# A change to a kernel

A Trainium2 kernel in Tile. Each change is traced through the code before it is run; then its result is given, and at the end why.

## The inputs

From the reference program:

~~~python
kernel_name = 'mk_prb_d1_jaxref_r4_1b7da6'
~~~

The reference program's inputs, by name, type and shape:

~~~text
L0_attn_hidden_states: float32 [1, 2048, 1024]
L0_attn_in_proj_w: float32 [10304, 1024]
L0_attn_conv_weight: float32 [6144, 4]
L0_attn_conv_bias: float32 [6144]
L0_attn_dt_bias: float32 [64]
L0_attn_A_log: float32 [64]
L0_attn_D: float32 [64]
L0_attn_norm_weight: float32 [4096]
L0_attn_out_proj_w: float32 [1024, 4096]
L0_ffn_W_base: float32 [1024, 1024]
L0_ffn_b_base: float32 [1024]
L0_ffn_W_router: float32 [8, 1024]
L0_ffn_A: float32 [8, 16, 1024]
L0_ffn_B: float32 [8, 1024, 16]
~~~

## The kernel

This version passes the check below. Parts that the changes do not touch are left out, as marked.

~~~python
from contextlib import ExitStack
import concourse.bass as bass
import concourse.tile as tile
from concourse import mybir
from concourse.masks import make_identity
from concourse._compat import with_exitstack
F32 = mybir.dt.float32
AF = mybir.ActivationFunctionType
ALU = mybir.AluOpType
AX = mybir.AxisListType
L = 2048
DM = 1024
H = 64
HP = 64
G = 8
HG = H // G
INNER = H * HP
NCT = 48
KW = 4
NE = 8
RANK = 16
SCALING = 2.0
EPS = 1e-5
P = 128
TS = 1024
NS = L // TS
TB = 512
Q = 128
NQ = TB // Q
KT = DM // P
KH = KT // 2
NW = 12
PRE = 5
POST = 2
NSM = H + NE + NE * RANK
# ... lines 36 to 53 left out
):
    nc = tc.nc
    dram = ctx.enter_context(tc.tile_pool(name="dram", bufs=1, space=bass.MemoryType.DRAM))
    const = ctx.enter_context(tc.tile_pool(name="const", bufs=1))
    op = ctx.enter_context(tc.tile_pool(name="op", bufs=1))
    wp = ctx.enter_context(tc.tile_pool(name="wp", bufs=NW))
    ev = ctx.enter_context(tc.tile_pool(name="ev", bufs=4))
    sums = ctx.enter_context(tc.tile_pool(name="sums", bufs=1))
    ps_proj = ctx.enter_context(tc.tile_pool(name="ps_proj", bufs=4, space=bass.MemoryType.PSUM))
    ps_one = ctx.enter_context(tc.tile_pool(name="ps_one", bufs=1, space=bass.MemoryType.PSUM))
    scan_ctx = ExitStack()
    p1 = scan_ctx.enter_context(tc.tile_pool(name="p1", bufs=1))
    p2 = scan_ctx.enter_context(tc.tile_pool(name="p2", bufs=2))
    def mm(*args, **kw):
        tc.keep_in_program_order(nc.tensor.matmul(*args, **kw))
    def transpose(out, in_):
        tc.keep_in_program_order(nc.tensor.transpose(out, in_, ident))
    ones = const.tile([P, P], F32, name="ones")
    nc.vector.memset(ones, 1.0)
    ident = const.tile([P, P], F32, name="ident")
    make_identity(nc, ident)
    eps = const.tile([P, 1], F32, name="eps")
    nc.vector.memset(eps, EPS)
    x_view = xT.rearrange("(k p) l -> p k l", p=P)
    piece_of = {}
    def load_piece(s, i, tag, pool):
        t = pool.tile([P, KT, 2, Q], F32, tag=tag, name=f"piece_{s}_{i}")
        if s == 0:
            for h in range(2):
                nc.sync.dma_start(
                    t[:, 4 * h : 4 * h + 4].rearrange("p k n q -> p k (n q)"),
                    x_view[:, 4 * h : 4 * h + 4, i * 2 * Q : (i + 1) * 2 * Q],
                )
        else:
            for n in range(2):
                at = s * TS + n * TB + i * Q
                nc.sync.dma_start(t[:, :, n, :], x_view[:, :, at : at + Q])
        piece_of[s, i] = t
    load_piece(0, 0, "rawx", p1)
    load_piece(0, 1, "sg", p1)
    load_piece(0, 2, "xg", p2)
    load_piece(0, 3, "xg", p2)
    wsm = p1.tile([P, KT, NSM], F32, name="wsm")
    nc.sync.dma_start(wsm, w_small)
    dtb = p1.tile([P, H], F32, name="dtb")
    nc.sync.dma_start(dtb, dt_bias.to_broadcast([P, H]))
    na = p1.tile([P, H], F32, name="na")
    nc.sync.dma_start(na, a_log.to_broadcast([P, H]))
    cw = p1.tile([P, NCT, KW], F32, name="cw")
    nc.sync.dma_start(cw, conv_w)
    cb = p1.tile([P, NCT], F32, name="cb")
    nc.sync.dma_start(cb, conv_b)
    dsk = p1.tile([P, INNER // P], F32, name="dsk")
    nc.sync.dma_start(dsk, d_skip)
    nw = p1.tile([P, INNER // P], F32, name="nw")
    nc.sync.dma_start(nw, norm_w)
    bb = const.tile([P, KT], F32, name="bb")
    nc.sync.dma_start(bb, b_base)
    ops_of = {}
    def op_tile(j, name):
        return op.tile([P, KH, TB], F32, tag=f"op{j}", name=name)
    ops_of["x", 0] = [op_tile(j, f"op_{j}_0") for j in range(7)]
    xop_d = [dram.tile([P, KH, TB], F32, tag=f"xop_{j}", name=f"xop_{j}") for j in range(7)]
    def load_ops(s):
        ops = [None] * 7
        for j in (0, 5, 4, 1, 6, 2, 3):
            ops[j] = op_tile(j, f"op_{j}_{s}")
            nc.sync.dma_start(ops[j], xop_d[j])
        ops_of["x", s] = ops
    def normal(part, by, alu, out=None):
        nc.vector.tensor_tensor(
            part if out is None else out, part,
            by.unsqueeze(1).to_broadcast([P, part.shape[1], 2 * Q]), alu,
        )
    def ln_first(i):
        flat = piece_of[0, i].rearrange("p k n q -> p k (n q)")
        bank = ("aux", "y", "e", "st")[i]
        ps = ps_one.tile([P, 2 * Q], F32, tag=bank, name=f"ps_mean_0_{i}")
        for k in range(KT):
            mm(ps, ones, flat[:, k, :], start=(k == 0), stop=(k == KT - 1))
        mean = p2.tile([P, 2 * Q], F32, tag="state", name=f"mean_0_{i}")
        nc.scalar.activation(mean, ps, AF.Copy, scale=1.0 / DM)
        sqs = []
        for h in range(2):
            normal(flat[:, 4 * h : 4 * h + 4, :], mean, ALU.subtract)
            for k in (4 * h, 4 * h + 2):
                sq = ev.tile([P, 2, 2 * Q], F32, tag="ev", name=f"lsq_0_{i}_{k}")
                nc.scalar.activation(sq, flat[:, k : k + 2, :], AF.Square)
                sqs.append(sq)
        yield
        ps = ps_one.tile([P, 2 * Q], F32, tag=bank, name=f"ps_var_0_{i}")
        for k in range(KT):
            mm(ps, ones, sqs[k // 2][:, k % 2, :], start=(k == 0), stop=(k == KT - 1))
        std = p1.tile([P, 2 * Q], F32, tag="xdd", name=f"std_0_{i}")
        nc.scalar.activation(std, ps, AF.Sqrt, bias=eps, scale=1.0 / DM)
        nc.vector.reciprocal(std, std)
        cols = slice((i % 2) * 2 * Q, (i % 2 + 1) * 2 * Q)
        for h, j in enumerate((0, 1) if i < 2 else (6, 2)):
            normal(flat[:, 4 * h : 4 * h + 4, :], std, ALU.mult, ops_of["x", 0][j][:, :, cols])
        yield
    def first_sums():
        b11, b21, b22, t4, t1, t2, b12 = ops_of["x", 0]
        nc.vector.tensor_tensor(t1, b12, b11, ALU.subtract)
        nc.vector.tensor_tensor(t2, b22, t1, ALU.subtract)
        nc.vector.tensor_tensor(t4, b21, t2, ALU.subtract)
        yield
        nc.vector.tensor_tensor(b12, b22, b12, ALU.subtract)
        yield
    def ln_next(s, i):
        t = piece_of[s, i]
        flat = t.rearrange("p k n q -> p k (n q)")
        def pairs_sum(parts):
            a, b = parts[0], parts[2]
            nc.vector.tensor_tensor(a, a, parts[1], ALU.add)
            nc.vector.tensor_tensor(b, b, parts[3], ALU.add)
            nc.vector.tensor_tensor(a, a, b, ALU.add)
            return a
        def over_channels(of, name):
            ps = ps_one.tile([P, 2 * Q], F32, tag="aux", name=f"ps_{name}_{s}_{i}")
            for k in range(2):
                mm(ps, ones, of[:, k, :], start=(k == 0), stop=(k == 1))
            return ps
        a, b = (
            ev.tile([P, 2, 2 * Q], F32, tag="ev", name=f"half_{s}_{i}_{j}") for j in range(2)
        )
        nc.vector.tensor_tensor(a, flat[:, 0:2, :], flat[:, 2:4, :], ALU.add)
        nc.vector.tensor_tensor(b, flat[:, 4:6, :], flat[:, 6:8, :], ALU.add)
        nc.vector.tensor_tensor(a, a, b, ALU.add)
        yield
        ps = over_channels(a, "mean")
        mean = p2.tile([P, 2 * Q], F32, tag="lnst", name=f"mean_{s}_{i}")
        nc.scalar.activation(mean, ps, AF.Copy, scale=1.0 / DM)
        yield
        sqs = []
        for h in range(2):
            normal(flat[:, 4 * h : 4 * h + 4, :], mean, ALU.subtract)
            for k in (4 * h, 4 * h + 2):
                sq = ev.tile([P, 2, 2 * Q], F32, tag="ev", name=f"lsq_{s}_{i}_{k}")
                nc.scalar.activation(sq, flat[:, k : k + 2, :], AF.Square)
                sqs.append(sq)
        sq = pairs_sum(sqs)
        yield
        ps = over_channels(sq, "var")
        std = p2.tile([P, 2 * Q], F32, tag="lnst", name=f"std_{s}_{i}")
        nc.scalar.activation(std, ps, AF.Sqrt, bias=eps, scale=1.0 / DM)
        nc.vector.reciprocal(std, std)
        for h in range(2):
            normal(flat[:, 4 * h : 4 * h + 4, :], std, ALU.mult)
        yield
        b11, b12 = t[:, 0:KH, 0, :], t[:, 0:KH, 1, :]
        b21, b22 = t[:, KH:KT, 0, :], t[:, KH:KT, 1, :]
        cols = slice(i * Q, (i + 1) * Q)
        t4, t1, t2, t3 = (
            ev.tile([P, KH, Q], F32, tag="ev", name=f"t_{s}_{i}_{j}") for j in range(4)
        )
        nc.vector.tensor_tensor(t1, b12, b11, ALU.subtract)
        nc.vector.tensor_tensor(t2, b22, t1, ALU.subtract)
        nc.vector.tensor_tensor(t4, b21, t2, ALU.subtract)
        nc.vector.tensor_tensor(t3, b22, b12, ALU.subtract)
        for j, src in enumerate((b11, b21, b22, t4, t1, t2, t3)):
            nc.sync.dma_start(xop_d[j][:, :, cols], src)
        yield
    dt_of, tot_of, decay_d = {}, {}, {}
    hw_d = dram.tile([P, L], F32, tag="hw_d", name="hw_d")
    def small_mm(ps, x_of):
        for k in range(KT):
            mm(ps, x_of(k), wsm[:, k, :], start=(k == 0), stop=(k == KT - 1))
    def small(s, i, chunks, sm, home):
        if s not in dt_of:
            dt_of[s] = p2.tile([P, 2 * NQ, H], F32, tag="dt", name=f"dt_{s}")
            tot_of[s] = p2.tile([P, 2 * NQ, H], F32, tag="tot", name=f"tot_{s}")
        nch = sm.shape[1]
        n = f"{s}_{i}"
        def tile(what, shape):
            pool, tag = home[what]
            return pool.tile(shape, F32, tag=tag, name=f"{what}_{n}")
        dt, u, u2, po = (tile(w, [P, nch, H]) for w in ("dtp", "u", "u2", "po"))
        nc.vector.tensor_tensor(
            dt, sm[:, :, 0:H], dtb.unsqueeze(1).to_broadcast([P, nch, H]), ALU.add
        )
        nc.vector.scalar_tensor_tensor(u, dt, -1.0, dt, ALU.mult, ALU.max)
        nc.scalar.activation(u, u, AF.Exp, scale=-1.0)
        nc.vector.tensor_scalar(dt, dt, 0.0, None, ALU.max)
        nc.vector.tensor_scalar(u2, u, 2.0, None, ALU.add)
        nc.vector.reciprocal(u2, u2)
        nc.vector.tensor_tensor(u, u, u2, ALU.mult)
        nc.vector.tensor_tensor(u2, u, u, ALU.mult)
        nc.vector.tensor_scalar(po, u2, 1.0 / 19.0, None, ALU.mult)
        for k in range(8, 0, -1):
            nc.vector.scalar_tensor_tensor(po, po, 1.0 / (2 * k + 1), u2, ALU.add, ALU.mult)
        nc.vector.scalar_tensor_tensor(po, po, 1.0, u, ALU.add, ALU.mult)
        dts = dt_of[s][:, chunks, :]
        nc.vector.scalar_tensor_tensor(dts, po, 2.0, dt, ALU.mult, ALU.add)
        at, ex = tile("at", [P, nch, H]), tile("ex", [P, nch, H])
        nc.vector.tensor_tensor(at, dts, na.unsqueeze(1).to_broadcast([P, nch, H]), ALU.mult)
        nc.scalar.activation(ex, at, AF.Exp)
        yield
        ps = ps_one.tile([P, nch, H], F32, tag="st", name=f"ps_tot_{n}")
        mm(
            ps.rearrange("p c h -> p (c h)"), ones, at.rearrange("p c h -> p (c h)"),
            start=True, stop=True,
# ... lines 255 to 257 left out
        for c0 in range(0, nch, NQ):
            m = min(NQ, nch - c0)
            ps = ps_one.tile([H, m, Q], F32, tag="aux", name=f"ps_da_{n}_{c0}")
# ... lines 261 to 269 left out
        da_d = dram.tile([nch, H, Q], F32, tag=f"da_d_{n}", name=f"da_d_{n}")
        nc.sync.dma_start(da_d.rearrange("c h t -> h c t"), da)
        run_d = dram.tile([nch, H, Q], F32, tag=f"run_d_{n}", name=f"run_d_{n}")
        nc.sync.dma_start(run_d.rearrange("c h t -> h c t"), run)
        for c, of in enumerate(range(2 * NQ)[chunks]):
# ... lines 275 to 278 left out
        def best(src, name):
            m = p1.tile([P, nch, 1], F32, tag=f"m_{name}", name=f"m_{name}_{n}")
            nc.vector.tensor_reduce(m, src, AX.X, ALU.max)
            oh = p1.tile([P, nch, NE], F32, tag=f"oh_{name}", name=f"oh_{name}_{n}")
            nc.vector.tensor_tensor(oh, src, m.to_broadcast([P, nch, NE]), ALU.is_equal)
            nc.vector.tensor_tensor(oh, oh, rank_b, ALU.mult)
            f = p1.tile([P, nch, 1], F32, tag="first", name=f"first_{name}_{n}")
            nc.vector.tensor_reduce(f, oh, AX.X, ALU.max)
            nc.vector.tensor_tensor(oh, oh, f.to_broadcast([P, nch, NE]), ALU.is_equal)
            return m, oh
        m1, oh1 = best(lg, "a")
        rest = p1.tile([P, nch, NE], F32, tag="rest", name=f"rest_{n}")
# ... lines 291 to 308 left out
        for c0 in range(0, nch, NQ):
            m = min(NQ, nch - c0)
            ps = ps_one.tile([P, m, Q], F32, tag="aux", name=f"ps_hw_{n}_{c0}")
# ... lines 312 to 318 left out
    def left_operands(key, quarters, fresh):
        q11, q12, q21, q22 = quarters
        t = {}
        def load(what, src):
            t[what] = wp.tile([P, KH, P], F32, tag="w", name=f"{what}_{key}")
            nc.sync.dma_start(t[what], src)
        def add(what, x, y, alu):
            t[what] = wp.tile([P, KH, P], F32, tag="w", name=f"{what}_{key}")
            nc.gpsimd.tensor_tensor(t[what], t[x], t[y], alu)
            d = dram.tile([P, KH, P], F32, tag=f"{what}_{key}", name=f"{what}_{key}_d")
            nc.sync.dma_start(d, t[what])
            kept[key, what] = d
# ... lines 331 to 347 left out
    def pair(key, name, quarters, ops, quarter, fresh, early=None):
        t = left_operands(key, quarters, fresh)
        ws = [t[i] for i in ("a11", "a12", "s4", "a22", "s1", "s2", "s3")]
        if early:
            early()
        yield
        ops = ops()
        pa, px, py = (
            ps_proj.tile([P, TB], F32, tag="proj", name=f"ps_{t}_{name}") for t in "axy"
        )
        def product(ps, i, first):
            for k in range(KH):
                mm(
                    ps, ws[i - 1][:, k, :], ops[i - 1][:, k, :],
                    start=(first and k == 0), stop=(k == KH - 1), skip_group_check=True,
                )
        def tmp(t):
            return sums.tile([P, TB], F32, tag=f"sum_{t}", name=f"{t}_{name}")
        product(pa, 1, True)
        s1 = tmp("s1")
        nc.scalar.copy(s1, pa)
        yield
        product(px, 6, True)
        s16 = tmp("s16")
        nc.vector.tensor_tensor(s16, px, s1, ALU.add)
        yield
        product(py, 5, True)
        s15 = tmp("s15")
        nc.vector.tensor_tensor(s15, py, s1, ALU.add)
        yield
        product(pa, 2, False)
        quarter(0, 0, pa, None)
        yield
        product(px, 7, False)
        quarter(1, 1, px, s15)
        yield
        product(py, 3, False)
        quarter(0, 1, py, s16)
        yield
        product(px, 4, False)
        quarter(1, 0, px, s1)
        yield
    def plain_pair(key, name, quarters, ops, quarter):
# ... lines 391 to 393 left out
        b11, b21, b22, _, _, _, b12 = ops()
        for n, (lo, hi) in enumerate(((b11, b21), (b12, b22))):
            for m in range(2):
                ps = ps_proj.tile([P, TB], F32, tag="proj", name=f"ps_p_{name}")
# ... lines 398 to 405 left out
    def stored(to, first_tile, s, func):
        def quarter(m, n, ps, add):
            e = ev.tile([P, TB], F32, tag="ev", name="ev")
            if add is None:
                nc.scalar.activation(e, ps, func)
            else:
                nc.vector.tensor_tensor(e, ps, add, ALU.add)
                if func != AF.Copy:
                    nc.scalar.activation(e, e, func)
            at = s * TS + n * TB
            nc.sync.dma_start(to[:, first_tile + m, at : at + TB], e)
        return quarter
    raw_d = [dram.tile([P, 6, L], F32, tag=f"raw_{g}", name=f"raw_{g}") for g in range(G)]
    gate_d = [dram.tile([P, 4, L], F32, tag=f"gate_{g}", name=f"gate_{g}") for g in range(G)]
    y_d = [dram.tile([P, 4, L], F32, tag=f"y_{g}", name=f"y_{g}") for g in range(G)]
    base_d = dram.tile([P, KT, L], F32, tag="base", name="base_d")
    first_d = dram.tile([P, KT, L], F32, tag="first", name="first_d")
    def halves(w0, w1):
        return w0[:, 0:KH, :], w0[:, KH:KT, :], w1[:, 0:KH, :], w1[:, KH:KT, :]
    def out_quarters(kb, dp):
        w0, w1 = w_out[2 * kb, dp], w_out[2 * kb + 1, dp]
        return w0[:, 0], w1[:, 0], w0[:, 1], w1[:, 1]
    def ahead(pairs):
        prev = None
        for p in pairs:
            next(p)
            if prev is not None:
                yield from prev
            prev = p
        yield from prev
# ... lines 436 to 460 left out
        for dp in range(4):
# ... lines 462 to 465 left out
    def kb_ops(s, kb, pool, tag):
        b = [[None] * 2 for _ in range(2)]
        for k, n, j in ((0, 0, 0), (0, 1, 6), (1, 1, 2), (1, 0, 1)):
            b[k][n] = pool.tile([P, KH, TB], F32, tag=f"{tag}{j}", name=f"yop_{s}_{kb}_{j}")
            at = s * TS + n * TB
            nc.sync.dma_start(b[k][n], y_d[2 * kb + k][:, :, at : at + TB])
        t1, t2, t4 = (
            pool.tile([P, KH, TB], F32, tag=f"{tag}{j}", name=f"yop_{s}_{kb}_{j}")
            for j in (4, 5, 3)
        )
        nc.vector.tensor_tensor(t1, b[0][1], b[0][0], ALU.subtract)
        nc.vector.tensor_tensor(t2, b[1][1], t1, ALU.subtract)
        nc.vector.tensor_tensor(b[0][1], b[1][1], b[0][1], ALU.subtract)
        nc.vector.tensor_tensor(t4, b[1][0], t2, ALU.subtract)
        ops_of[s, kb] = [b[0][0], b[1][0], b[1][1], t4, t1, t2, b[0][1]]
    N_IN = NS * (5 * G + 4) + 4
    stream = ahead(in_pairs())
    done = 0
    def products(n, side):
        nonlocal done
        left = list(side)
        for i in range(n):
            next(stream)
            done += 1
            take = -(-len(left) // (n - i))
            for step in left[:take]:
                step()
            left = left[take:]
        for step in left:
            step()
    def steps(gen, n):
        return [lambda: next(gen, None) for _ in range(n)]
    xbc_of = {}
    raw_of = {}
    def load_raw(s, g, half):
        n = f"{s}_{g}_{half}"
        rx = p1.tile([P, 4, TB + KW - 1], F32, tag="rawx", name=f"rawx_{n}")
        rb = p1.tile([P, 2, TB + KW - 1], F32, tag="rawb", name=f"rawb_{n}")
        at = s * TS + half * TB
        if at == 0:
            nc.vector.memset(rx[:, :, 0 : KW - 1], 0.0)
            nc.vector.memset(rb[:, :, 0 : KW - 1], 0.0)
            nc.sync.dma_start(rb[:, :, KW - 1 :], raw_d[g][:, 4:6, 0:TB])
            nc.sync.dma_start(rx[:, :, KW - 1 :], raw_d[g][:, 0:4, 0:TB])
        else:
            src = raw_d[g][:, :, at - KW + 1 : at + TB]
            nc.sync.dma_start(rb, src[:, 4:6])
            nc.sync.dma_start(rx, src[:, 0:4])
        raw_of[s, g, half] = rx, rb
    def conv(s, g, half):
        rx, rb = raw_of.pop((s, g, half))
        n = f"{s}_{g}_{half}"
        xg = p2.tile([P, 4, TB], F32, tag="xg", name=f"xg_{n}")
        bc = p2.tile([P, 2, TB], F32, tag="bc", name=f"bc_{n}")
        xbc_of[s, g, half] = xg, bc
        for dst, raw, tis in (
            (bc, rb, (32 + g, 40 + g)), (xg, rx, [4 * g + j for j in range(4)]),
        ):
            for i, ti in enumerate(tis):
                nc.scalar.activation(
                    dst[:, i, :], raw[:, i, 0:TB], AF.Identity,
                    bias=cb[:, ti : ti + 1], scale=cw[:, ti, 0:1],
                )
            for i, ti in enumerate(tis):
                for k in range(1, KW):
                    nc.vector.scalar_tensor_tensor(
                        dst[:, i, :], raw[:, i, k : k + TB], cw[:, ti, k : k + 1],
                        dst[:, i, :], ALU.mult, ALU.add,
                    )
                if i % 2:
                    two = dst[:, i - 1 : i + 1, :]
                    nc.scalar.activation(two, two, AF.Silu)
                yield
    mid_of = {}
    decay_of = {}
    def load_decays(s, g, half, c):
        da_d, run_d = decay_d[s, half * NQ + c]
        n = f"{s}_{g}_{half}_{c}"
        dab = p2.tile([P, HG * Q], F32, tag="dab", name=f"dab_{n}")
        nc.sync.dma_start(
            dab,
            da_d[g * HG : (g + 1) * HG, :].rearrange("h t -> (h t)").unsqueeze(0)
            .to_broadcast([P, HG * Q]),
        )
        ecp = p2.tile([P, 4, Q], F32, tag="ecp", name=f"ecp_{n}")
        runs = run_d[g * HG : (g + 1) * HG, :].rearrange("(j a) t -> a j t", a=2)
        for a in range(2):
            nc.sync.dma_start(
                ecp[a * HP : (a + 1) * HP],
                runs[a].unsqueeze(0).to_broadcast([HP, 4, Q]),
            )
        decay_of[s, g, half, c] = dab.rearrange("p (h t) -> p h t", t=Q), ecp
    def scan_a(s, g, half, c):
        key = s, g, half, c
        n = f"{s}_{g}_{half}_{c}"
        dab, ecp = decay_of.pop(key)
        hs = slice(g * HG, (g + 1) * HG)
        cs = slice(c * Q, (c + 1) * Q)
        es = p1.tile([P, HG, Q], F32, tag="es", name=f"es_{n}")
        nc.vector.tensor_tensor_scan(
            es.rearrange("p h t -> p (h t)"), dab.rearrange("p h t -> p (h t)"), here, 0.0,
            ALU.mult, ALU.add,
        )
        yield
        xg, bc = xbc_of[s, g, half]
        psm = ps_one.tile([P, 2, Q], F32, tag="aux", name=f"ps_cb_{n}")
        mm(psm[:, 0, :], bc[:, 0, cs], bc[:, 1, cs], start=True, stop=True)
        transpose(psm[:, 1, :], bc[:, 0, cs])
        cbm = p2.tile([P, Q], F32, tag="cbm", name=f"cbm_{n}")
        nc.scalar.copy(cbm, psm[:, 0, :])
        bt = p2.tile([P, Q], F32, tag="bt", name=f"bt_{n}")
        nc.scalar.copy(bt, psm[:, 1, :])
        ms = dab
        nc.vector.tensor_tensor(
            ms, es, cbm.unsqueeze(1).to_broadcast([P, HG, Q]), ALU.mult
        )
        yield
        pst = ps_one.tile([P, 4, Q], F32, tag="aux", name=f"ps_xt_{n}")
        for j in range(4):
            transpose(pst[:, j, :], xg[:, j, cs])
        xdt = p2.tile([P, HG, HP], F32, tag="xdt", name=f"xdt_{n}")
        nc.vector.tensor_tensor(
            xdt, pst.rearrange("p j (a q) -> p (j a) q", q=HP),
            dt_of[s][:, half * NQ + c, hs].unsqueeze(2).to_broadcast([P, HG, HP]), ALU.mult,
        )
        xdd = p1.tile([P, HG, HP], F32, tag="xdd", name=f"xdd_{n}")
        nc.gpsimd.tensor_tensor(
            xdd, xdt, es[:, :, Q - 1 : Q].to_broadcast([P, HG, HP]), ALU.mult
        )
        mid_of[key] = ms, ecp, bt, xdt, xdd
        yield
    y_of = {}
    state_of = {}
    def scan_b(s, g, half, c):
        xg, bc = xbc_of[s, g, half]
        ms, ecp, bt, xdt, xdd = mid_of.pop((s, g, half, c))
        n = f"{s}_{g}_{half}_{c}"
        hs = slice(g * HG, (g + 1) * HG)
        cs = slice(c * Q, (c + 1) * Q)
        begins, ends = half == 0 and c == 0, half == 1 and c == NQ - 1
        first = s == 0 and begins
        last = s == NS - 1 and ends
        if c == 0:
            y_of[s, g, half] = p1.tile([P, 4, TB], F32, tag="y", name=f"y_{n}")
        if begins:
            state_of[g] = p2.tile([P, HG * HP], F32, tag="state", name=f"state_{s}_{g}")
# ... lines 612 to 615 left out
        psy = ps_one.tile([P, 4, Q], F32, tag="y", name=f"ps_y_{n}")
        pse = None if first else ps_one.tile([P, 4, Q], F32, tag="e", name=f"ps_e_{n}")
        for h in range(HG):
            a, j = h % 2, h // 2
            o = slice(a * HP, (a + 1) * HP)
            mm(psy[o, j, :], xdt[:, h, :], ms[:, h, :], start=True, stop=True)
        if not first:
            for h in range(HG):
                a, j = h % 2, h // 2
                o = slice(a * HP, (a + 1) * HP)
                mm(
                    pse[o, j, :], sv[:, h * HP : (h + 1) * HP], bc[:, 1, cs],
                    start=True, stop=True,
                )
        if first:
            nc.vector.tensor_copy(y[:, :, cs], psy)
        else:
            nc.vector.tensor_tensor(ecp, ecp, pse, ALU.mult)
            nc.vector.tensor_tensor(y[:, :, cs], ecp, psy, ALU.add)
        if last:
            return
        pss = ps_one.tile([P, HG * HP], F32, tag="st", name=f"ps_st_{n}")
        mm(pss, bt, xdd.rearrange("p h q -> p (h q)"), start=True, stop=True)
        if first:
            nc.scalar.copy(sv, pss)
        else:
            s3 = sv.rearrange("p (h q) -> p h q", q=HP)
            nc.gpsimd.tensor_tensor(
                s3, s3,
                tot_of[s][:, half * NQ + c, hs].unsqueeze(2).to_broadcast([P, HG, HP]),
                ALU.mult,
            )
            nc.vector.tensor_tensor(sv, sv, pss, ALU.add)
        if ends:
            kept["state", g] = dram.tile([P, HG * HP], F32, tag=f"st_{g}", name=f"st_{g}")
            nc.sync.dma_start(kept["state", g], sv)
    sg_of = {}
    def load_gate(s, g, half):
        sg = p1.tile([P, 4, TB], F32, tag="sg", name=f"sg_{s}_{g}_{half}")
        at = s * TS + half * TB
        nc.sync.dma_start(sg, gate_d[g][:, :, at : at + TB])
        sg_of[s, g, half] = sg
    norm_of = {}
    def norm_squares(s, g, half):
        y, xg = y_of[s, g, half], xbc_of[s, g, half][0]
        for j in range(4):
            nc.vector.scalar_tensor_tensor(
                xg[:, j, :], xg[:, j, :], dsk[:, 4 * g + j : 4 * g + j + 1], y[:, j, :],
                ALU.mult, ALU.add,
            )
            if j % 2:
# ... lines 667 to 671 left out
    def norm_mean(s, g, half):
        y = y_of[s, g, half]
        ps = ps_one.tile([P, TB], F32, tag="aux", name=f"ps_nv_{s}_{g}_{half}")
        mm(ps, ones, y[:, 0, :], start=True, stop=True)
        std = p1.tile([P, TB], F32, tag="rms", name=f"rms_{s}_{g}_{half}")
        nc.scalar.activation(std, ps, AF.Sqrt, bias=eps, scale=1.0 / (4 * P))
        norm_of[s, g, half] = std
    def norm_gate(s, g, half):
        xg, std = xbc_of[s, g, half][0], norm_of[s, g, half]
        nc.vector.reciprocal(std, std)
        yield
        nc.vector.tensor_tensor(xg, xg, sg_of[s, g, half], ALU.mult)
        yield
        for j in range(4):
            nc.vector.scalar_tensor_tensor(
                xg[:, j, :], xg[:, j, :], nw[:, 4 * g + j : 4 * g + j + 1], std,
                ALU.mult, ALU.mult,
            )
            if j % 2:
                at = s * TS + half * TB
                nc.sync.dma_start(
                    y_d[g][:, j - 1 : j + 1, at : at + TB], xg[:, j - 1 : j + 1, :]
                )
                yield
    here = p1.tile([P, HG * Q], F32, name="here")
    for h in range(HG):
        nc.gpsimd.tensor_copy(here[:, h * Q : (h + 1) * Q], ident)
    zero = p1.tile([H, Q], F32, name="zero")
    nc.gpsimd.memset(zero, 0.0)
    rank = p1.tile([P, NE], F32, name="rank")
    for e in range(NE):
        nc.gpsimd.memset(rank[:, e : e + 1], float(NE - e))
    nc.scalar.activation(na, na, AF.Exp)
    nc.vector.tensor_scalar(na, na, -1.0, None, ALU.mult)
    lns = [ln_first(i) for i in range(NQ)]
    sm0 = p1.tile([P, 2 * NQ, NSM], F32, tag="y", name="sm_0")
    def small_first(i):
        for c in range(2 * i, 2 * i + 2):
            ps = ps_one.tile(
                [P, NSM], F32, tag=("y", "e", "st", "aux")[c % 4], name=f"ps_sm_0_{c}"
            )
            lo, hi = (0, 1) if i < 2 else (6, 2)
            cols = slice((c % NQ) * Q, (c % NQ + 1) * Q)
            small_mm(ps, lambda k: ops_of["x", 0][hi if k >= KH else lo][:, k % KH, cols])
            nc.scalar.copy(sm0[:, c, :], ps)
    next(lns[0])
    next(lns[1])
    next(lns[0])
    next(lns[2])
    next(lns[1])
    small_first(0)
    next(lns[3])
    next(lns[2])
    small_first(1)
    next(stream)
    next(lns[3])
    next(stream)
    small_first(2)
    small_first(3)
    op_sums = first_sums()
    next(op_sums)
    next(stream)
    next(stream)
    next(op_sums)
    home = {
        "dtp": (p2, "xdt"), "u": (p2, "ecp"), "u2": (p2, "ecp"), "po": (p2, "xdt"),
        "at": (p2, "ecp"), "ex": (p1, "xdd"), "da": (p1, "es"), "run": (p2, "dab"),
        "hw": (p2, "bc"),
    }
    later = small(0, 0, slice(0, 2 * NQ), sm0, home)
    next(later)
    blank = [lambda: None]
    one = lambda: next(later, None)
    products(14, blank * 7 + [one, one, one] + blank * 2 + [one] + blank)
    blocks = [(s, g, h) for s in range(NS) for g in range(G) for h in range(2)]
    load_raw(*blocks[0])
    load_decays(*blocks[0], 0)
    products(14, steps(conv(*blocks[0]), 7))
    load_decays(*blocks[0], 1)
    for _ in scan_a(*blocks[0], 0):
        pass
    done = 7 * PRE
    n_slots = len(blocks) * NQ
    total = 7 * (N_IN - POST)
    slot = 0
    first_of_last = n_slots - 3 * NQ
    plan = [
        (0, 7 * PRE), (n_slots // 2 - NQ, 7 * (5 * G + 4 + 3) + 2),
        (first_of_last, 7 * (NS * 5 * G + 4 - 2) + 2), (n_slots, total),
    ]
    def target(slot):
        for (s0, p0), (s1, p1_) in zip(plan, plan[1:]):
            if slot <= s1:
                return p0 + (p1_ - p0) * (slot - s0) // (s1 - s0)
    home = {w: (p1, w) for w in ("dtp", "u", "u2", "po", "at", "ex", "da", "run")}
    home["hw"] = p1, "da"
    ln = rest = iter(())
    for b, blk in enumerate(blocks):
        s, g, half = blk
        prev = blocks[b - 1] if b else None
        nxt = blocks[b + 1] if b + 1 < len(blocks) else None
        this = (1, g - 2) if s == 0 and 2 <= g < 2 + NQ else None
        piece, after = (this, None) if half == 0 else (None, this)
        for c in range(NQ):
            slot += 1
            n = target(slot) - done
            follow = (*blk, c + 1) if c + 1 < NQ else (*nxt, 0) if nxt else None
            second = (*blk, c + 2) if c + 2 < NQ else (*nxt, c + 2 - NQ) if nxt else None
            side = []
            if c == 0 and after:
                next(ln)
            if c == 1 and after:
                next(ln)
            if c == (1 if after else 0) and nxt:
                side += [lambda: load_raw(*nxt)]
            if c in (1, 2) and nxt:
                if c == 1:
                    conv_steps = conv(*nxt)
                side += steps(conv_steps, 4)
            if c == 2:
                side += [lambda: load_gate(*blk)]
            if c == 3 and piece:
                load_piece(*piece, "rawx", p1)
                ln = ln_next(*piece)
            if c == 1 and after:
                sm = p1.tile([P, 2, NSM], F32, tag="sm", name=f"sm_{after[0]}_{after[1]}")
                ps = ps_one.tile([P, 2, NSM], F32, tag="aux", name=f"ps_sm_{after[1]}")
                for h in range(2):
                    small_mm(ps[:, h, :], lambda k: piece_of[after][:, k, h, :])
                nc.scalar.copy(sm, ps)
                rest = small(*after, slice(after[1], 2 * NQ, NQ), sm, home)
                side += steps(rest, 1)
            if c in (2, 3) and after:
                next(rest)
                side += steps(rest, 2)
            a = scan_a(*follow) if follow else iter(())
            parts = [side[i * len(side) // n : (i + 1) * len(side) // n] for i in range(n)]
            products(1, parts[0])
            if c == 0 and prev:
                norm_mean(*prev)
            scan_b(*blk, c)
            if second:
                load_decays(*second)
            next(a, None)
            if c == 0 and prev:
                out = norm_gate(*prev)
                parts[1:4] = [[*p, lambda: next(out, None)] for p in parts[1:4]]
                parts[3] += [lambda: next(out, None)] * 2
            if c == NQ - 1:
                sq = norm_squares(*blk)
                parts[1] += steps(sq, 2)
                parts[2] += steps(sq, 1)
            products(1, parts[1])
            if c == 0 and after:
                next(ln)
            products(1, parts[2])
            next(a, None)
            products(1, parts[3])
            next(a, None)
            if c == NQ - 1 and piece:
                next(ln)
            for i in range(4, n):
                products(1, parts[i])
            if c == NQ - 1 and piece:
                next(ln)
    norm_mean(*blocks[-1])
    for _ in norm_gate(*blocks[-1]):
        pass
    for _ in stream:
        pass
    scan_ctx.close()
    oo = ctx.enter_context(tc.tile_pool(name="oo", bufs=1))
    po = ctx.enter_context(tc.tile_pool(name="po", bufs=2))
    pacc = ctx.enter_context(tc.tile_pool(name="pacc", bufs=9))
    acc_of = {}
    hw_of = {}
    def load_acc(s, dp):
        cols = slice(s * TS, (s + 1) * TS)
        if dp == 0:
            hw_of[s] = oo.tile([P, TS], F32, tag="hwT", name=f"hwT_{s}")
            nc.sync.dma_start(hw_of[s], hw_d[:, cols])
        lob = po.tile([P, 2, P], F32, tag="lob", name=f"lob_{s}_{dp}")
        nc.sync.dma_start(
            lob, lora_b[:, 2 * dp * P : (2 * dp + 2) * P].rearrange("p (m o) -> p m o", m=2)
        )
        accs = []
        for m in range(2):
            d = 2 * dp + m
            acc = pacc.tile([P, TS], F32, tag="acc", name=f"acc_{s}_{d}")
            accs.append(acc)
            nc.sync.dma_start(acc, x_view[:, d, cols])
            for src in (base_d, first_d)[: 2 - s]:
                part = po.tile([P, TS], F32, tag="part", name=f"part_{s}_{d}")
                nc.sync.dma_start(part, src[:, d, cols])
                nc.vector.tensor_tensor(acc, acc, part, ALU.add)
        acc_of[s, dp] = accs, lob
    def add_lora(s, dp):
        accs, lob = acc_of[s, dp]
        for m in range(2):
            d = 2 * dp + m
            for n in range(2):
                bank = ("y", "e", "st", "aux")[2 * m + n]
                ps = ps_one.tile([P, TB], F32, tag=bank, name=f"ps_lora_{s}_{d}_{n}")
                half = slice(n * TB, (n + 1) * TB)
                mm(ps, lob[:, m, :], hw_of[s][:, half], start=True, stop=True)
                nc.vector.scalar_tensor_tensor(
                    accs[m][:, half], ps, bb[:, d : d + 1], accs[m][:, half],
                    ALU.add, ALU.add,
                )
    todo = [(s, kb) for s in range(NS) for kb in range(G // 2) if (s, kb) != (0, 0)]
    def out_pairs():
        for i, (s, kb) in enumerate(todo):
            if i == 0:
                kb_ops(s, kb, oo, "yo")
            begins = i == 0 or todo[i - 1][0] != s
            for dp in range(4):
                def quarter(m, n, ps, add, s=s, kb=kb, dp=dp, begins=begins):
                    if begins and m + n == 0:
                        add_lora(s, dp)
                    to = acc_of[s, dp][0][m][:, n * TB : (n + 1) * TB]
                    nc.vector.tensor_tensor(to, to, ps, ALU.add)
                    if add is not None:
                        nc.vector.tensor_tensor(to, to, add, ALU.add)
                    if kb == G // 2 - 1:
                        at = s * TS + n * TB
                        row = (2 * dp + m) * P
                        nc.sync.dma_start(outT[row : row + P, at : at + TB], to)
                if dp == 1 and i + 1 < len(todo):
                    kb_ops(*todo[i + 1], *((op, "op") if i % 2 == 0 else (oo, "yo")))
                yield pair(
                    f"o{kb}_{dp}", f"o_{s}_{kb}_{dp}", out_quarters(kb, dp),
                    lambda s=s, kb=kb: ops_of[s, kb],
                    quarter, s == 0,
                    (lambda s=s, dp=dp: load_acc(s, dp)) if begins else None,
                )
    for _ in ahead(out_pairs()):
        pass
def kernel(**inputs):
    import numpy as np
    import concourse.bacc as bacc
    from concourse.bass_utils import run_bass_kernel_spmd
    v = {k.split("_", 2)[2] if k.startswith("L0_attn_") else k[3:]: np.asarray(a) for k, a in inputs.items()}
    def out_major(w):
        o, i = w.shape
        return w.reshape(o // P, P, i // P, P).transpose(0, 3, 2, 1)
    w_in = v["in_proj_w"]
    n_big = INNER + NCT * P
    small = np.concatenate(
        [w_in[n_big:], v["ffn_W_router"], v["ffn_A"].reshape(NE * RANK, DM)], axis=0
    )
    arrays = {
        "xT": v["hidden_states"][0].T,
        "w_in": out_major(w_in[:n_big]),
        "w_small": small.reshape(NSM, KT, P).transpose(2, 1, 0),
        "conv_w": v["conv_weight"].reshape(NCT, P, KW).transpose(1, 0, 2),
        "conv_b": v["conv_bias"].reshape(NCT, P).T,
        "dt_bias": v["dt_bias"].reshape(1, H),
        "a_log": v["A_log"].reshape(1, H),
        "d_skip": np.repeat(v["D"], HP).reshape(INNER // P, P).T,
        "norm_w": v["norm_weight"].reshape(INNER // P, P).T,
        "w_out": v["out_proj_w"].reshape(4, 2, P, G, 4, P).transpose(3, 0, 5, 1, 4, 2),
        "w_base": out_major(v["ffn_W_base"]),
        "b_base": v["ffn_b_base"].reshape(KT, P).T,
        "lora_b": v["ffn_B"].transpose(0, 2, 1).reshape(NE * RANK, DM),
    }
    arrays = {f"in_{k}_dram": np.ascontiguousarray(a) for k, a in arrays.items()}
    nc = bacc.Bacc("TRN2", target_bir_lowering=False, num_devices=1)
    args = [
        nc.dram_tensor(k, a.shape, mybir.dt.from_np(a.dtype), kind="ExternalInput").ap()
        for k, a in arrays.items()
    ]
    args.append(nc.dram_tensor("out_0_dram", (DM, L), F32, kind="ExternalOutput").ap())
    with tile.TileContext(nc) as tc:
        mamba_lora_kernel(tc, *args)
    r = run_bass_kernel_spmd(nc, [arrays], core_ids=[0])
    return np.ascontiguousarray(np.asarray(r.results[0]["out_0_dram"]).T)[None]
~~~

## The check

Each version is built for the chip and then run in the instruction-level simulator with its race detector on. The run must end, and the outputs must be finite and agree with the reference within bounds. A version can fail by a data race, a semaphore race, a deadlock, NaN or inf, wrong values, a read of memory that it has not written, or a refusal by the build. The simulator fills memory that was never written with NaN and refuses most reads of bytes that still belong to an earlier tile. Tile gives a tile its slot at its first write; tiles of one tag take their slots in the order in which the code first writes them, while other ready work may be reordered; a deadlock over slots is found when the kernel is built. The race detector takes semaphore waits and drains, with what follows from them, as order. Queue order serves between TensorE's matmuls and transposes, except in the row-tile case below; on another engine it does not order a compute instruction's write after an earlier compute instruction's read, whatever the distance. It also counts as data races, when nothing orders them, two engines on one PSUM bank and 32-partition quadrant, reads included; two matmuls from different row tiles of one tiling mode into one bank and quadrant; and two Pool instructions in which different Q7 cores both read or both write the same 16 partitions, the cores being counted from each operand's start partition. A wait on an engine's compute instruction covers its earlier compute instructions. Most reads of SBUF or PSUM bytes last written under another tensor's name are refused, padding included.

## Change 1, to the kernel above

~~~diff
--- before.py
+++ after.py
@@ -125,12 +125,33 @@
             part if out is None else out, part,
             by.unsqueeze(1).to_broadcast([P, part.shape[1], 2 * Q]), alu,
         )
+    def pairs_sum(parts):
+        a, b = parts[0], parts[2]
+        nc.vector.tensor_tensor(a, a, parts[1], ALU.add)
+        nc.vector.tensor_tensor(b, b, parts[3], ALU.add)
+        nc.vector.tensor_tensor(a, a, b, ALU.add)
+        return [a[:, 0, :], a[:, 1, :]]
+    def halved(flat, name):
+        a, b = (
+            ev.tile([P, 2, 2 * Q], F32, tag="ev", name=f"half_{name}_{j}") for j in range(2)
+        )
+        nc.vector.tensor_tensor(a, flat[:, 0:2, :], flat[:, 2:4, :], ALU.add)
+        nc.vector.tensor_tensor(b, flat[:, 4:6, :], flat[:, 6:8, :], ALU.add)
+        nc.vector.tensor_tensor(a, a, b, ALU.add)
+        return [a[:, 0, :], a[:, 1, :]]
+    def over_channels(of, bank, name):
+        ps = ps_one.tile([P, 2 * Q], F32, tag=bank, name=f"ps_{name}")
+        for k, part in enumerate(of):
+            mm(ps, ones, part, start=(k == 0), stop=(k == len(of) - 1))
+        return ps
     def ln_first(i):
         flat = piece_of[0, i].rearrange("p k n q -> p k (n q)")
         bank = ("aux", "y", "e", "st")[i]
-        ps = ps_one.tile([P, 2 * Q], F32, tag=bank, name=f"ps_mean_0_{i}")
-        for k in range(KT):
-            mm(ps, ones, flat[:, k, :], start=(k == 0), stop=(k == KT - 1))
+        if i < 2:
+            of = [flat[:, k, :] for k in range(KT)]
+        else:
+            of = halved(flat, f"0_{i}")
+        ps = over_channels(of, bank, f"mean_0_{i}")
         mean = p2.tile([P, 2 * Q], F32, tag="state", name=f"mean_0_{i}")
         nc.scalar.activation(mean, ps, AF.Copy, scale=1.0 / DM)
         sqs = []
@@ -140,10 +161,12 @@
                 sq = ev.tile([P, 2, 2 * Q], F32, tag="ev", name=f"lsq_0_{i}_{k}")
                 nc.scalar.activation(sq, flat[:, k : k + 2, :], AF.Square)
                 sqs.append(sq)
-        yield
-        ps = ps_one.tile([P, 2 * Q], F32, tag=bank, name=f"ps_var_0_{i}")
-        for k in range(KT):
-            mm(ps, ones, sqs[k // 2][:, k % 2, :], start=(k == 0), stop=(k == KT - 1))
+        if i < 2:
+            of = [sqs[k // 2][:, k % 2, :] for k in range(KT)]
+        else:
+            of = pairs_sum(sqs)
+        yield
+        ps = over_channels(of, bank, f"var_0_{i}")
         std = p1.tile([P, 2 * Q], F32, tag="xdd", name=f"std_0_{i}")
         nc.scalar.activation(std, ps, AF.Sqrt, bias=eps, scale=1.0 / DM)
         nc.vector.reciprocal(std, std)
@@ -162,25 +185,9 @@
     def ln_next(s, i):
         t = piece_of[s, i]
         flat = t.rearrange("p k n q -> p k (n q)")
-        def pairs_sum(parts):
-            a, b = parts[0], parts[2]
-            nc.vector.tensor_tensor(a, a, parts[1], ALU.add)
-            nc.vector.tensor_tensor(b, b, parts[3], ALU.add)
-            nc.vector.tensor_tensor(a, a, b, ALU.add)
-            return a
-        def over_channels(of, name):
-            ps = ps_one.tile([P, 2 * Q], F32, tag="aux", name=f"ps_{name}_{s}_{i}")
-            for k in range(2):
-                mm(ps, ones, of[:, k, :], start=(k == 0), stop=(k == 1))
-            return ps
-        a, b = (
-            ev.tile([P, 2, 2 * Q], F32, tag="ev", name=f"half_{s}_{i}_{j}") for j in range(2)
-        )
-        nc.vector.tensor_tensor(a, flat[:, 0:2, :], flat[:, 2:4, :], ALU.add)
-        nc.vector.tensor_tensor(b, flat[:, 4:6, :], flat[:, 6:8, :], ALU.add)
-        nc.vector.tensor_tensor(a, a, b, ALU.add)
-        yield
-        ps = over_channels(a, "mean")
+        of = halved(flat, f"{s}_{i}")
+        yield
+        ps = over_channels(of, "st", f"mean_{s}_{i}")
         mean = p2.tile([P, 2 * Q], F32, tag="lnst", name=f"mean_{s}_{i}")
         nc.scalar.activation(mean, ps, AF.Copy, scale=1.0 / DM)
         yield
@@ -191,9 +198,9 @@
                 sq = ev.tile([P, 2, 2 * Q], F32, tag="ev", name=f"lsq_{s}_{i}_{k}")
                 nc.scalar.activation(sq, flat[:, k : k + 2, :], AF.Square)
                 sqs.append(sq)
-        sq = pairs_sum(sqs)
-        yield
-        ps = over_channels(sq, "var")
+        of = pairs_sum(sqs)
+        yield
+        ps = over_channels(of, "st", f"var_{s}_{i}")
         std = p2.tile([P, 2 * Q], F32, tag="lnst", name=f"std_{s}_{i}")
         nc.scalar.activation(std, ps, AF.Sqrt, bias=eps, scale=1.0 / DM)
         nc.vector.reciprocal(std, std)
@@ -584,10 +591,13 @@
         for j in range(4):
             transpose(pst[:, j, :], xg[:, j, cs])
         xdt = p2.tile([P, HG, HP], F32, tag="xdt", name=f"xdt_{n}")
-        nc.vector.tensor_tensor(
-            xdt, pst.rearrange("p j (a q) -> p (j a) q", q=HP),
-            dt_of[s][:, half * NQ + c, hs].unsqueeze(2).to_broadcast([P, HG, HP]), ALU.mult,
-        )
+        x_t = pst.rearrange("p j (a q) -> p (j a) q", q=HP)
+        for h in range(HG):
+            at = g * HG + h
+            nc.scalar.activation(
+                xdt[:, h, :], x_t[:, h, :], AF.Copy,
+                scale=dt_of[s][:, half * NQ + c, at : at + 1],
+            )
         xdd = p1.tile([P, HG, HP], F32, tag="xdd", name=f"xdd_{n}")
         nc.gpsimd.tensor_tensor(
             xdd, xdt, es[:, :, Q - 1 : Q].to_broadcast([P, HG, HP]), ALU.mult
@@ -717,12 +727,12 @@
     next(lns[0])
     next(lns[1])
     next(lns[0])
-    next(lns[2])
     next(lns[1])
     small_first(0)
+    next(lns[2])
+    small_first(1)
     next(lns[3])
     next(lns[2])
-    small_first(1)
     next(stream)
     next(lns[3])
     next(stream)
@@ -770,40 +780,33 @@
         s, g, half = blk
         prev = blocks[b - 1] if b else None
         nxt = blocks[b + 1] if b + 1 < len(blocks) else None
-        this = (1, g - 2) if s == 0 and 2 <= g < 2 + NQ else None
-        piece, after = (this, None) if half == 0 else (None, this)
+        i, stage = divmod(b - 2, 3)
+        piece, after = (1, i), stage
+        if not (s == 0 and 0 <= i < NQ):
+            piece = after = None
         for c in range(NQ):
             slot += 1
             n = target(slot) - done
             follow = (*blk, c + 1) if c + 1 < NQ else (*nxt, 0) if nxt else None
             second = (*blk, c + 2) if c + 2 < NQ else (*nxt, c + 2 - NQ) if nxt else None
             side = []
-            if c == 0 and after:
+            if c == 0 and nxt:
+                side += [lambda: load_raw(*nxt)]
+            if after == 0 and c == 1:
+                load_piece(*piece, "sg", p1)
+                ln = ln_next(*piece)
+            if after == 0 and c == 2:
                 next(ln)
-            if c == 1 and after:
-                next(ln)
-            if c == (1 if after else 0) and nxt:
-                side += [lambda: load_raw(*nxt)]
+            if after == 0 and c == 3:
+                side += steps(ln, 1)
+            if after == 1 and c in (0, 2, 3):
+                side += steps(rest, 1)
             if c in (1, 2) and nxt:
                 if c == 1:
                     conv_steps = conv(*nxt)
                 side += steps(conv_steps, 4)
-            if c == 2:
+            if c == 2 and after != 0:
                 side += [lambda: load_gate(*blk)]
-            if c == 3 and piece:
-                load_piece(*piece, "rawx", p1)
-                ln = ln_next(*piece)
-            if c == 1 and after:
-                sm = p1.tile([P, 2, NSM], F32, tag="sm", name=f"sm_{after[0]}_{after[1]}")
-                ps = ps_one.tile([P, 2, NSM], F32, tag="aux", name=f"ps_sm_{after[1]}")
-                for h in range(2):
-                    small_mm(ps[:, h, :], lambda k: piece_of[after][:, k, h, :])
-                nc.scalar.copy(sm, ps)
-                rest = small(*after, slice(after[1], 2 * NQ, NQ), sm, home)
-                side += steps(rest, 1)
-            if c in (2, 3) and after:
-                next(rest)
-                side += steps(rest, 2)
             a = scan_a(*follow) if follow else iter(())
             parts = [side[i * len(side) // n : (i + 1) * len(side) // n] for i in range(n)]
             products(1, parts[0])
@@ -822,18 +825,26 @@
                 parts[1] += steps(sq, 2)
                 parts[2] += steps(sq, 1)
             products(1, parts[1])
-            if c == 0 and after:
-                next(ln)
             products(1, parts[2])
             next(a, None)
             products(1, parts[3])
             next(a, None)
-            if c == NQ - 1 and piece:
+            if after == 0 and c in (1, 2):
                 next(ln)
             for i in range(4, n):
                 products(1, parts[i])
-            if c == NQ - 1 and piece:
+            if after == 0 and c == 1:
                 next(ln)
+            if after == 0 and c == 3:
+                sm = p1.tile([P, 2, NSM], F32, tag="sm", name=f"sm_{piece[0]}_{piece[1]}")
+                ps = ps_one.tile([P, 2, NSM], F32, tag="st", name=f"ps_sm_{piece[1]}")
+                for h in range(2):
+                    small_mm(ps[:, h, :], lambda k: piece_of[piece][:, k, h, :])
+                nc.scalar.copy(sm, ps)
+                rest = small(*piece, slice(piece[1], 2 * NQ, NQ), sm, home)
+                load_gate(*blk)
+            if (after, c) in ((1, 1), (2, 0)):
+                next(rest)
     norm_mean(*blocks[-1])
     for _ in norm_gate(*blocks[-1]):
         pass
@@ -860,11 +871,21 @@
             acc = pacc.tile([P, TS], F32, tag="acc", name=f"acc_{s}_{d}")
             accs.append(acc)
             nc.sync.dma_start(acc, x_view[:, d, cols])
-            for src in (base_d, first_d)[: 2 - s]:
-                part = po.tile([P, TS], F32, tag="part", name=f"part_{s}_{d}")
-                nc.sync.dma_start(part, src[:, d, cols])
-                nc.vector.tensor_tensor(acc, acc, part, ALU.add)
         acc_of[s, dp] = accs, lob
+    def add_part(s, dp, src, name):
+        for m in range(2):
+            d = 2 * dp + m
+            acc = acc_of[s, dp][0][m]
+            part = po.tile([P, TS], F32, tag="part", name=f"part_{name}_{s}_{d}")
+            nc.sync.dma_start(part, src[:, d, s * TS : (s + 1) * TS])
+            nc.vector.tensor_tensor(acc, acc, part, ALU.add)
+    def early(i, s, kb, dp):
+        if (s, kb) in firsts:
+            load_acc(s, dp)
+        elif todo[i - 1] in firsts:
+            add_part(s, dp, base_d, "base")
+        elif s == 0 and todo[i - 2] in firsts:
+            add_part(s, dp, first_d, "first")
     def add_lora(s, dp):
         accs, lob = acc_of[s, dp]
         for m in range(2):
@@ -878,12 +899,13 @@
                     accs[m][:, half], ps, bb[:, d : d + 1], accs[m][:, half],
                     ALU.add, ALU.add,
                 )
-    todo = [(s, kb) for s in range(NS) for kb in range(G // 2) if (s, kb) != (0, 0)]
+    todo = [(s, kb) for s in (1, 0) for kb in range(G // 2) if (s, kb) != (0, 0)]
+    firsts = [(1, 0), (0, 1)]
     def out_pairs():
         for i, (s, kb) in enumerate(todo):
             if i == 0:
                 kb_ops(s, kb, oo, "yo")
-            begins = i == 0 or todo[i - 1][0] != s
+            begins = (s, kb) in firsts
             for dp in range(4):
                 def quarter(m, n, ps, add, s=s, kb=kb, dp=dp, begins=begins):
                     if begins and m + n == 0:
@@ -901,8 +923,8 @@
                 yield pair(
                     f"o{kb}_{dp}", f"o_{s}_{kb}_{dp}", out_quarters(kb, dp),
                     lambda s=s, kb=kb: ops_of[s, kb],
-                    quarter, s == 0,
-                    (lambda s=s, dp=dp: load_acc(s, dp)) if begins else None,
+                    quarter, s == 1 and kb > 0,
+                    lambda i=i, s=s, kb=kb, dp=dp: early(i, s, kb, dp),
                 )
     for _ in ahead(out_pairs()):
         pass
~~~

### Trace

**Step 1, inventory.**
- Hunk 1: `pairs_sum`, `halved`, `over_channels` are hoisted. For pieces 2 and 3, `ln_first` sums channels on Vector first (tag "ev", banks "e"/"st").
- Hunk 2: the variance sum gets the same split before the yield.
- Hunks 3-4: `ln_next` uses the helpers; its bank moves "aux" → "st".
- Hunk 5: `xdt` is written by eight ScalarE Copy activations with a [P,1] scale, not one Vector op.
- Hunk 6: opening order of `lns` and `small_first`.
- Hunks 7-8: three blocks per piece of s=1; the piece takes tag "sg"; `load_raw` always at c==0; `rest` steps and `load_gate` move; `ps_sm` goes to "st".
- Hunks 9-11: output halves run s=1 then s=0; base and first parts are added in later rows; `fresh` changes.

**Step 2, do the sums keep their meaning?** `halved` puts k0+k2+k4+k6 in row 0 and k1+k3+k5+k7 in row 1; two ones-matmuls add the rows, giving all 8 tiles. `pairs_sum` adds squares of pairs 0+1 and 2+3, then both. `of` has 8 or 2 entries, and start and stop follow `len(of)`. Values hold.

**Step 3, can the four "ev" slots lock in the opening?** Piece 2 takes a, b, then four squares; after `pairs_sum` only sqs[0] stays, until var2. Piece 3 needs a3, b3: three slots are free. Its four squares may then wait for a fourth slot, held by sqs[0] of piece 2. TensorE order is mean3, var2; mean3 needs only a3, and var2 needs only the earlier `pairs_sum`. Neither needs a piece 3 square, so the slot comes free. Pieces 0 and 1 keep their order (mean0, mean1, var0, var1).

**Step 4, opening banks and data.** Sequence: mean0 aux, mean1 y, var0 aux, var1 y, sm0 y, sm1 e, mean2 e, sm2 st, sm3 aux, mean3 st, var2 e, var3 st. Each tile's reader is coded before the tag's next writer. `small_first(1)` reads columns 256-511 of ops 0 and 1, written by the second `next(lns[1])`, which precedes it. Chunks 4-7 still follow both later pieces.

**Step 5, the new `xdt`.** `x_t[:, h, :]` is [128,64] fp32 in PSUM; ScalarE may read PSUM, and the Trainium skill (ScalarE activation tables) allows a per-partition pointer scale. `at = g*HG + h` matches the former `hs`. Copy's bias stays the default. Eight heads fill all 512 columns before GpSimd and TensorE read the tile. Is `dt_of[1]` filled by then? That is a question for `rest`, step 7.

**Step 6, the piece in "sg" (one slot).** At b=2, i=0, stage 0. c=0: `norm_gate` of the previous block reads the old sg; its five `next(out)` calls fall in parts 1-3 of c=0. c=1: `load_piece` writes 2048 floats, the same as [4,512]. `ln` calls: #1 (halved) and #2 (mean) at c=1, #3 (squares) at c=2 start, #4 (normalise) after part 3, #5 (sums and DMAs) at c=3 as side work. Then `small_mm` reads the piece and `load_gate(*blk)` is coded after all of it. The c==2 gate load is skipped by `after != 0`, so each block has exactly one. The next reader is `norm_gate` at c=0 of b=3. No reader of the piece comes after the gate load.

Between #3 and #4 four products may store "ev" tiles; sqs[0] holds one slot and three circulate. var does not depend on a later store, so no cycle forms.

**Step 7, count of `rest` steps.** `small` is partly left out. The former code called it side, `next`, side×2, `next`, side×2; its second bare `next` is call 5 and did not raise, so there are at least 5 yields for two chunks. The opening makes 5 calls for eight chunks and that suffices. New calls: c=0, (1,1), c=2, c=3 of stage 1, then (2,0): five, and the bare ones are calls 2 and 5. No StopIteration arises. Piece 3 runs b=11 to 13, all with s==0, and ends before `load_decays` first asks for s=1 at b=15. "sm" is next written at b=5 c=3, after b=4 c=0.

**Step 8, is `raw_d` written before the earlier `load_raw`?** Now it is at c=0 also for half 1 of g=2..5. Slot 8g+5, the rate (331-35)/60 = 4.93 per slot, so pairs done ≈ 8.5+5.64g; g=2: 19.8, g=5: 36.7. With three raw pairs leading each group of five, 5g+8 are needed: 18 and 33. The pair order in `in_pairs` is left out; g=0, tighter (8.5 against 8), already loaded at c=0 in the passing code, and `plan`'s `5 * G + 4 + 3` is consistent with the four other pairs coming after the groups. The margin closes it as far as printed.

`xop_d` of piece 3 is now complete at slot 48 (about 38.8 pairs), while s=1's products start around pair 44. The exact place of `load_ops` is unseen, but room remains.

**Step 9, the "st" bank.** mean, var and `ps_sm` (2·200·4 = 1600 bytes, under 2 KiB) alternate with `ps_st` and `ps_tot` in code order. Each is evacuated before the code's next "st" write; `ps_sm`'s two groups are sequential, so the second start clears only bits of a finished group, per the Trainium skill (PSUM). Closed.

**Step 10, `early` and the rows.** `todo` = (1,0),(1,1),(1,2),(1,3),(0,1),(0,2),(0,3). i=0: load, and `todo[-1]` is not consulted. i=1: base for s=1. i=2, 3: nothing. i=4: load s=0. i=5: base. i=6: first. Each part is added before the last row's quarter sends `to` out. So, LoRA and bias apart, s=1 gets x, base, rows 0-3; s=0 gets x, base, first, rows 1-3. Complete.

**Step 11, kept operands.** `fresh` is true for s=1, kb 1-3, which run first; s=0 then reads them. kb=0 at s=1 is not fresh: its operands come from the stream, as for the former s=1 row. "acc": eight live plus one; the second tile of (0,0) waits on (1,0)'s finished output, coded earlier. hwT_0 waits on hwT_1's last `add_lora` at i=0. `part` has two slots, each released by its own add. The initial `kb_ops` reads y of s=1 after all blocks. No fault.

**Step 12, weighing.** No certain fault was met. The riskiest access is the piece placed in "sg"; `load_gate(*blk)` after `small_mm` closes it. Residual doubt lies in the unseen yields of `small`, the order in `in_pairs`, and Copy with a pointer scale at the builder. The forecast is a pass.

Verdict before the run: it passes the check (chance of passing: 84 in 100).

### Result

The version passed the check. It also gave the right result on a Trainium2 chip.

## Why change 1 passed

A near version deadlocked:

~~~text
DeadlockException: Deadlock detected!
Tile half_0_2_0_241 (needed by I-243, InstTensorTensor from kernel.py::138) is waiting for a slot of tag 'ev' of pool 'ev' (bufs=4); all of that tag's slots are held by lsq_0_1_0_218, lsq_0_1_2_220, lsq_0_1_4_223, lsq_0_1_6_225.
Tile a21_x0_2_528 (needed by I-529, InstDMACopy from kernel.py::331) is waiting for a slot of tag 'w' of pool 'wp' (bufs=12); all of that tag's slots are held by a11_x0_0_349, a11_x0_1_373, a11_x0_2_526, a12_x0_0_363, a12_x0_1_387, a21_x0_0_351, a22_x0_0_353, a22_x0_1_377, s1_x0_1_379, s2_x0_1_383, s3_x0_1_389, s4_x0_1_393.
[cut]
~~~

From that version to this one:

~~~diff
--- before.py
+++ after.py
@@ -728,10 +728,10 @@
     next(lns[1])
     next(lns[0])
-    next(lns[2])
     next(lns[1])
     small_first(0)
+    next(lns[2])
+    small_first(1)
     next(lns[3])
     next(lns[2])
-    small_first(1)
     next(stream)
     next(lns[3])
~~~

The tight place is tag "ev" with `bufs=4` in the opening. The squares of piece 1 fill all four slots, and only its variance matmuls, issued by the second `next(lns[1])`, release them. Through `halved`, piece 2 now needs two "ev" tiles before its mean matmuls.

`mm` wraps each matmul in `tc.keep_in_program_order`, so TensorE keeps the coded order. In the near version `next(lns[2])` stands before the second `next(lns[1])`. Mean 2 waits for the half sum, the half sum for a slot, the slot for variance 1, and variance 1 stands behind mean 2. The message names both ends: `half_0_2_0_241`, needed by I-243, with `lsq_0_1_0_218`, `lsq_0_1_2_220`, `lsq_0_1_4_223` and `lsq_0_1_6_225` holding every slot. The stalled tag 'w' is likely a consequence.

Here `next(lns[1])` and `small_first(0)` come before `next(lns[2])`, so variance 1 is already ahead on TensorE and frees the slots. The kernel before the change kept the old order safely because its mean 2 read `flat[:, k, :]` directly and needed no "ev" tile. The rule comes from the code and the message: a slot's last reader must not be ordered behind an instruction that needs the slot.

The trace in hindsight. Step 3 decided it, only in part. It asked about the four "ev" slots and wrote the order "(mean0, mean1, var0, var1)"; what frees them is that variance 1 stands ahead of piece 2. But it worked out only the handover from piece 2 to piece 3; it did not say that piece 1's four squares hold every slot when `halved` begins. Step 12 named the "sg" piece as the riskiest access, and the near run shows the opening order was tighter.



Steps 7, 8 and 11 leaned on left-out lines of `small`, `in_pairs` and `left_operands`. The pass settles that the five `rest` calls suffice, that `raw_d` and `xop_d` are written in time, and that the builder takes Copy with a pointer scale.

To carry over. When a step kept in program order on TensorE gains an operand from a shared slot pool, list who holds every slot at that point and check that as many slots as the operand needs come free without waiting for a TensorE reader coded after it.
